# A change to a kernel

A Trainium2 kernel in raw Bass. Each change is traced through the code before it is run; then its result is given, and at the end why.

## The inputs

The reference program's inputs, by name, type and shape:

~~~text
x: float32 [2, 512, 128]
ctx_1024: float32 [2, 154, 128]
mask_BxS2_bk0: bool [2, 154]
mask_BxS_ik0: int32 [2, 512]
L0_xattn_Wq: float32 [32, 128]
L0_xattn_bq: float32 [32]
L0_xattn_Wk: float32 [32, 128]
L0_xattn_bk: float32 [32]
L0_xattn_Wo: float32 [128, 1024]
L0_xattn_bo: float32 [128]
L0_ffn_ln1_w: float32 [128]
L0_ffn_ln1_b: float32 [128]
L0_ffn_ln2_w: float32 [128]
L0_ffn_ln2_b: float32 [128]
L0_ffn_conv_w: float32 [128, 1, 3]
L0_ffn_attn_w: float32 [128, 384]
L0_ffn_proj_w: float32 [128, 128]
L0_ffn_router_w: float32 [128, 4]
L0_ffn_expert_wv: float32 [4, 128, 1024]
L0_ffn_expert_proj: float32 [4, 512, 128]
L1_xattn_Wq: float32 [128, 1024]
L1_xattn_Wkv: float32 [128, 2048]
L1_xattn_Wout: float32 [1024, 128]
L1_xattn_bout: float32 [128]
L1_ffn_Win: float32 [128, 64]
L1_ffn_bin_: float32 [64]
L1_ffn_W1: float32 [64, 16]
L1_ffn_b1: float32 [64, 16]
L1_ffn_W2: float32 [64, 16]
L1_ffn_b2: float32 [64]
L1_ffn_Wout: float32 [64, 128]
L1_ffn_bout: float32 [128]
~~~

## The kernel

This version passes the check below. Parts that the changes do not touch are left out, as marked.

~~~python
from contextlib import ExitStack
import numpy as np
import concourse.bass as bass
from concourse import mybir
F32 = mybir.dt.float32
BF16 = mybir.dt.bfloat16
I32 = mybir.dt.int32
U8 = mybir.dt.uint8
ALU = mybir.AluOpType
ACT = mybir.ActivationFunctionType
AX = mybir.AxisListType
P = 128
B, T, D = 2, 512, 128
QT = T // P
NT = B * QT
KEYS = 154
KM, KR = 128, 26
KPAD = 160
HA, HDA = 8, 4
HB, HDB = 16, 8
HC, HDC = 16, 64
GH = 8
BANK_HEADS = ((0, 3), (3, 6), (6, 8))
UW = GH * KEYS
# ... lines 25 to 31 left out
LEAST = -3.0e38
# ... lines 33 to 36 left out
SPLIT = 9 * HDB
# ... lines 38 to 53 left out
        self.t, self.at = tensor, 0
    def f32(self, cols, rows=P):
        a = self.t[0:rows, self.at:self.at + cols]
        self.at += cols
        return a
    def bf16(self, cols, rows=P):
        return self.f32(cols // 2, rows).bitcast(BF16)
def program(nc, t_in, out):
    ctx = ExitStack()
    with ctx:
        def sb(name, shape, dt=F32):
            return ctx.enter_context(nc.sbuf_tensor(name, shape, dt))
        def sem(name):
            return ctx.enter_context(nc.semaphore(name))
        X = sb("X", [P, NT, D])
# ... lines 69 to 72 left out
        HC2 = sb("HC2", [P, B, T])
        vec = sb("vec", [P, V_N])
        rowv = sb("rowv", [P, R_N, D])
        cst = sb("cst", [P, 3, P])
        cstb = sb("cstb", [P, 3, P], BF16)
        cossin = sb("cossin", [P, 2, T])
        ctxT = sb("ctxT", [P, B, KPAD])
# ... lines 80 to 88 left out
        mraw = sb("mraw", [P, 2, GH])
        umax = sb("umax", [P, 2, GH])
        usum = sb("usum", [P, 3, GH])
        urec = sb("urec", [P, 3, GH])
# ... lines 93 to 98 stand in the diff
        mx = sb("mx", [P, 2, NT])
        chosen = sb("chosen", [P, B, QT + 1, E], BF16)
        beforeb = sb("beforeb", [P, P], BF16)
# ... lines 102 to 124 left out
        cbias = sb("cbias", [P, D])
        aqkv = sb("aqkv", [P, 5, P])
        projw = sb("projw", [P, D])
# ... lines 128 to 142 stand in the diff
        yn = c.f32(QT * D).rearrange("p (t d) -> p t d", t=QT)
        yT = c.f32(T).rearrange("p (t q) -> p t q", t=QT)
        BIGW = 22016
# ... lines 146 to 150 left out
        K4 = c.f32(B * 2 * KEYS).rearrange("p (b j k) -> p b j k", b=B, j=2)
# ... lines 152 to 155 left out
        at = c.at
        wk4, wq4 = c.f32(P), c.f32(P)
        zeroA = big[:, at:c.at]
# ... lines 159 to 166 left out
        ks, qs = [], []
# ... lines 168 to 171 left out
        at = c.at
        qk = c.f32(2 * T).rearrange("p (s t) -> p s t", s=2)
        tsin = c.f32(2 * T).rearrange("p (s t) -> p s t", s=2)
        assert c.at <= at + 4 * T
        c.at = at
# ... lines 177 to 182 left out
        c.at = HB * T - E * FC * D
        pj = c.f32(E * FC * D).rearrange("p (e f d) -> p e f d", e=E, f=FC)
        c.at = HB * T
# ... lines 186 to 188 left out
        assert c.at <= 2 * HB * T
        c.at = 2 * HB * T
        XS = c.f32(SLOTS * D).rearrange("p (s d) -> p s d", s=SLOTS)
        assert c.at <= BIGW, c.at
        XST = [HC2[:].rearrange("p b t -> p (b t)"), HT[:].rearrange("p b t -> p (b t)")]
        c = Carve(big)
        c.at = 3 * UW + 4 * BLK * P
        sT = c.f32(B * T)
        RJ = c.f32(GH * B * T).rearrange("p (j t) -> p j t", j=GH)
        inner = c.f32(2 * B * T).rearrange("p (r t) -> p r t", r=2)
        assert c.at <= BIGW, c.at
        PS = ctx.enter_context(nc.psum_tensor("PS", [P, 8, 512], F32))
# ... lines 201 to 213 stand in the diff
                    yield "k", c
# ... lines 215 to 225 stand in the diff
        PREC = list(prec_jobs())
# ... lines 227 to 238 stand in the diff
                    at += 1
                banks = [ring[(at + j) % len(ring)] for j in range(1 + pair)]
                at += len(banks)
                FOLD_BANKS.append(banks)
                FOLD_AFTER.append(max(used.get(k, 0) for k in banks))
# ... lines 244 to 252 stand in the diff
        zeroed = sem("zeroed")
        onesb_ready = sem("onesb_ready")
        zeroedC = sem("zeroedC")
# ... lines 256 to 264 left out
        preC_mm, preC_act = sem("preC_mm"), sem("preC_act")
# ... lines 266 to 275 left out
        qkv_mm, qkv_read, v_ready, qk_ready, part_step = (sem(n) for n in (
# ... lines 277 to 281 left out
        s_mm, s_max = sem("s_mm"), sem("s_max")
        s1_mm, s1_max = sem("s1_mm"), sem("s1_max")
        m_part, m_turned, m_copied = sem("m_part"), sem("m_turned"), sem("m_copied")
# ... lines 285 to 292 left out
        slots_loaded = [[sem(f"slots_loaded{b}_{part}") for part in range(2)] for b in range(B)]
# ... lines 294 to 303 left out
        stored = sem("stored")
        own_dve = sem("own_dve")
        UNITS = {"A": NT, "C": 2 * NT}
# ... lines 307 to 312 stand in the diff
        T_BANK = {"A": 4, "C": 3}
        OUT_BANK = {"A": 7, "C": 6}
        SHIFTS = {"A": 2, "C": 3}
        Z_OWN, Z_CTX, Z_EARLY, Z_SLOT, Z_ALL = 1, 2, 5, 6, 13 + SLOTS
        PARTS = ((0, QT), (QT, NT - 1), (NT - 1, NT))
# ... lines 318 to 322 left out
        J_JOIN = GH - 2
        J_FIRST = 2
        J_EARLY1 = 6
# ... lines 326 to 360 stand in the diff
            return 4 if n >= NS - 2 else 5 - n % 2
# ... lines 362 to 368 stand in the diff
        @block.sync
        def _(sp):
            i = t_in
            sp.dma_start(ctxT[:, :, 0:KEYS], i["ctxT"]).then_inc(ld_a, 16)
            sp.dma_start(cst[:], i["consts"]).then_inc(ld_cst, 16)
# ... lines 374 to 378 left out
            sp.dma_start(mask_words, i["mask_keys"].to_broadcast([P, B * KEYS // 4])).then_inc(ld_mask, 16)
            sp.dma_start(vec[:], i["vec"]).then_inc(ld_vec, 16)
            sp.dma_start(rowv[:], i["rows"].unsqueeze(0).to_broadcast([P, R_N, D])).then_inc(ld_rows, 16)
# ... lines 382 to 384 left out
            sp.dma_start(wqT, i["C_WqT"].rearrange("(c p) d -> p c d", p=P)).then_inc(ld_c, 16)
            sp.dma_start(wout, i["C_Wout"].rearrange("(c p) o -> p c o", p=P)).then_inc(ld_c, 16)
            sp.dma_start(aqkv[:], i["B_qkv"].rearrange("p (s n) -> p s n", s=5)).then_inc(ld_b, 16)
            sp.dma_start(cossin[:], i["cossin"]).then_inc(ld_b, 16)
# ... lines 389 to 391 left out
            for b in range(B):
                sp.dma_start(scr_x[b].rearrange("(s p) d -> p s d", p=P),
                             zrow[:].unsqueeze(1).to_broadcast([P, SLOTS, D])).then_inc(slots_zeroed, 16)
# ... lines 395 to 399 left out
            for b in range(B):
                sp.dma_start(ks[b][SPLIT:SHIFT].rearrange("r h t -> r (h t)").rearrange("r (n p) -> r n p", p=P),
                             onesb[0:3].unsqueeze(1).to_broadcast([3, HB * T // P, P])).then_inc(ones_ready, 16)
            def store_maxima(c):
                b, g = divmod(c, HB // HG)
                sp.wait_ge(m_copied, c + 1)
# ... lines 406 to 408 left out
            for b in range(B):
                for a in range(3):
                    sp.wait_ge(part_ready[b], a + 1)
                    sp.dma_start(scr_qk[b, 1].rearrange("(x y d) h t -> y (d h) x t", x=3, y=3)[a],
                                 P3[:, 1, a, :].unsqueeze(1).to_broadcast([P, 3, T])).then_inc(scr_written[b], 16)
                    sp.dma_start(scr_qk[b, 0].rearrange("(x y d) h t -> x (d h) y t", x=3, y=3)[a],
                                 P3[:, 0, a, :].unsqueeze(1).to_broadcast([P, 3, T])).then_inc(scr_written[b], 16)
# ... lines 416 to 418 left out
                for g in range(HB // HG):
                    hs = slice(HG * g, HG * g + HG)
                    sp.dma_start(ks[b][0:SPLIT, hs, :], scr_qk[b, 1, :, hs, :]).then_inc(stack_ready[b][g], 16)
                    sp.dma_start(qs[b][0:SPLIT, hs, :], scr_qk[b, 0, :, hs, :]).then_inc(stack_ready[b][g], 16)
# ... lines 423 to 426 left out
            for b in range(B):
# ... lines 428 to 430 left out
                for part, (lo, hi) in enumerate(SLOT_PARTS):
                    sp.dma_start(XS[:, lo:hi], scr_x[b].rearrange("(s p) d -> p s d", p=P)[:, lo:hi]).then_inc(slots_loaded[b][part], 16)
# ... lines 433 to 435 left out
            for k, ((lo, hi), _) in enumerate(PIECES):
                sp.wait_ge(ffn_added, k + 1)
                sp.dma_start(out.rearrange("b (t p) d -> p (b t) d", p=P)[:, lo:hi, :], X[:, lo:hi, :]).then_inc(stored, 16)
            sp.wait_ge(stored, 16 * len(PIECES))
        @block.gpsimd
        def _(pool):
            pool.memset(onesb[:], 1.0).then_inc(onesb_ready, 1)
            pool.memset(zeroA, 0.0).then_inc(zeroed, 1)
            pool.memset(ctxT[:, :, KEYS:KPAD], 0.0).then_inc(zeroed, 1)
# ... lines 445 to 453 left out
            def unit_norms(st, between={}):
                for u in range(UNITS[st]):
# ... lines 456 to 462 left out
                    pool.tensor_tensor(pn[:, 0:GH * P].rearrange("p (h k) -> p h k", h=GH),
                                       Pt[u % 3][:, :, 0:KM], r.to_broadcast([P, GH, KM]), ALU.mult).then_inc(unit_norm[st], 1)
                    pool.tensor_tensor(pn[:, GH * P:BLK * P].rearrange("p (h k) -> p h k", h=GH)[:, :, 0:KR],
                                       Pt[u % 3][:, :, KM:KEYS], r.to_broadcast([P, GH, KR]), ALU.mult).then_inc(unit_norm[st], 1)
# ... lines 467 to 565 left out
        def _(dve):
            own = Own(dve, own_dve)
            tile = lambda n: slice(n, n + 1)
            def ln_stats(name, src, b, ready, tiles=None):
                ready()
                lo, hi = tiles or (b * QT, b * QT + QT)
# ... lines 572 to 584 left out
            def units_A(between={}):
# ... lines 586 to 588 left out
                for u in range(NT + 1):
                    if u < NT:
# ... lines 591 to 600 left out
                        for k in range(2):
                            m = umax[:, u % 2, 4 * k:4 * k + 4].rearrange("p (g j) -> p g j", j=2)
                            dve.scalar_tensor_tensor(
                                Pt[u % 3][:, 4 * k:4 * k + 4, :].rearrange("p (g j) k -> p g j k", j=2), s[:, 2 * k:2 * k + 2], LEAST,
                                m.unsqueeze(3).to_broadcast([P, 2, 2, KEYS]), ALU.max, ALU.subtract).then_inc(unit_shift["A"], 1)
# ... lines 606 to 618 left out
            def unit_shifts(u, bias):
# ... lines 620 to 623 left out
                for k, (h0, h1) in enumerate(BANK_HEADS):
                    s = PS[:, score_bank("C", u) + k, 0:(h1 - h0) * KEYS].rearrange("p (h k) -> p h k", h=h1 - h0)
                    dve.scalar_tensor_tensor(
                        Pt[u % 3][:, h0:h1, :], s, bias(u),
                        umax[:, u % 2, h0:h1].unsqueeze(2).to_broadcast([P, h1 - h0, KEYS]),
                        ALU.add, ALU.subtract).then_inc(unit_shift["C"], 1)
# ... lines 630 to 649 left out
            def add_tile(st, n):
                dve.wait_ge(tile_mm[st], n + 1)
                dve.tensor_tensor(X[:, n, :], PS[:, OUT_BANK[st], 0:D], X[:, n, :], ALU.add).then_inc(tile_added[st], 1)
            for b in range(B):
                ln_stats("a", X, b, lambda: dve.wait_ge(ld_x[b], 16))
# ... lines 655 to 668 left out
            dve.scalar_tensor_tensor(b4, own4[:, 0:1], s4, e4, ALU.mult, ALU.add).then_inc(s4_ready, 1)
            def keys_by_head():
                dve.wait_ge(k4_mm, 1)
                dve.wait_ge(ld_mask, 16)
                for j in range(2):
                    own(dve.tensor_scalar(K4[:, :, j, :], PS[:, 0, 0:B * KEYS].rearrange("p (b k) -> p b k", b=B),
                                          own4[:, 1:2], hm4[:, j:j + 1], ALU.add, ALU.mult))
                own.wait()
                for j in range(2):
                    dve.scalar_tensor_tensor(K4[:, :, j, :], masku, r4, K4[:, :, j, :], ALU.mult, ALU.add).then_inc(k4_ready, 1)
            def x_plus(b, row):
                s = slice(QT * b, QT * b + QT)
                own(dve.tensor_tensor(X[:, s, :], X[:, s, :], row.unsqueeze(1).to_broadcast([P, QT, D]), ALU.add))
# ... lines 682 to 685 left out
            def second_queries():
                dve.wait_ge(s4_ready, 1)
                dve.wait_ge(q4_mm, 2)
                dve.tensor_scalar(Q4[:, 1, :], PS[:, Q4_BANK[1], :], s4, b4, ALU.mult, ALU.add).then_inc(q4_ready, 1)
# ... lines 690 to 695 stand in the diff
                own(dve.tensor_scalar(rowbias[:], rowbias[:], -1.0, 1.0, ALU.mult, ALU.add))
                own.wait()
                own(dve.tensor_scalar(rowbias[:], rowbias[:], -MASK_NEG, None, ALU.mult))
            keys_by_head()
            ln_apply("a", X, XN, 1)
            dve.wait_ge(ln_norm["a"], NT)
            def ln_u_stats(b):
                ln_stats("u", X, b, lambda: dve.wait_ge(tile_added["A"], QT * b + QT))
            def ln_b_stats(b):
                ln_apply("u", X, U, b)
                ln_stats("b", U, b, lambda: dve.wait_ge(ln_norm["u"], QT * b + QT))
            def convolve(b):
# ... lines 708 to 710 left out
                o = HC2[:, b, :]
                own(dve.tensor_scalar(o, h[:, 0:T], vec[:, V_CONV:V_CONV + 1], None, ALU.mult))
                own.wait()
                own(dve.scalar_tensor_tensor(o, h[:, 1:T + 1], vec[:, V_CONV + 1:V_CONV + 2], o, ALU.mult, ALU.add))
                own.wait()
                dve.scalar_tensor_tensor(o, h[:, 2:T + 2], vec[:, V_CONV + 2:V_CONV + 3], o,
                                         ALU.mult, ALU.add).then_inc(conv_ready, 1)
            def rotate(b):
# ... lines 719 to 726 stand in the diff
            def split_first():
                dve.wait_ge(qk_ready, 1)
                dve.tensor_copy(P3[:, :, 0, :], qk).then_inc(part_ready[0], 1)
                dve.wait_ge(part_ready[0], 1)
                own(dve.tensor_tensor(qk, qk, P3[:, :, 0, :], ALU.subtract))
                own.wait()
                dve.tensor_copy(P3[:, :, 1, :], qk).then_inc(part_ready[0], 1)
                dve.wait_ge(part_ready[0], 2)
                dve.tensor_tensor(P3[:, :, 2, :], qk, P3[:, :, 1, :], ALU.subtract).then_inc(part_ready[0], 1)
# ... lines 736 to 743 left out
            add_rotated()
            split_first()
            ln_b_stats(1)
# ... lines 747 to 752 stand in the diff
                dve.wait_ge(s_mm, m + 1)
                dve.tensor_reduce(mB[:, 0, 2 * hp:2 * hp + 2, qt], PS[:, bank:bank + 2, 0:(qt + 1) * P],
                                  AX.X, ALU.max, negate=True).then_inc(s_max, 1)
            def ring_maximum(k):
# ... lines 757 to 767 stand in the diff
                    dve.wait_ge(y_turned, g + 1)
                dve.tensor_copy(yg[:, g, :], PS[:, AV_BANK, :]).then_inc(yg_ready, 1)
            def normalise_group(b, g):
                n = QT * b + g
                dve.wait_ge(y_turned, n + 1)
                yv = PS[:, GROUP_BANK[b][g], :].rearrange("p (t j m) -> p t j m", t=QT, j=4)
                r = rB[:, n % 2, :].rearrange("p (t j) -> p t j", t=QT)
                own(dve.reciprocal(r.unsqueeze(3), yv[:, :, :, HDB:HDB + 1]))
# ... lines 776 to 778 left out
                dve.tensor_tensor(yn[:].rearrange("p t (h d) -> p t h d", h=HB)[:, :, 4 * g:4 * g + 4, :], yv[:, :, :, 0:HDB],
                                  r.unsqueeze(3).to_broadcast([P, QT, 4, HDB]), ALU.mult).then_inc(y_norm, 1)
            def add_attention(b):
                dve.wait_ge(proj_mm, b + 1)
                s = slice(QT * b, QT * b + QT)
                dve.tensor_tensor(U[:, s, :], PS[:, PROJ_BANK[b], :].rearrange("p (t d) -> p t d", t=QT), U[:, s, :],
                                  ALU.add).then_inc(attn_added, 1)
# ... lines 786 to 789 left out
            def weigh_router():
# ... lines 791 to 793 left out
                dve.tensor_scalar(rw2[:], rw[:], vec[:, V_LN2W:V_LN2W + 1], None, ALU.mult).then_inc(rw2_ready, 1)
                dve.tensor_scalar(ln2b[:], ones[:], vec[:, V_LN2B:V_LN2B + 1], None, ALU.mult).then_inc(rw2_ready, 1)
            def centre_router():
                dve.wait_ge(rw2_mm, 1)
                dve.wait_ge(rw2_ready, 2)
                dve.scalar_tensor_tensor(rwc[:], PS[:, LN_BANK, 0:E], -1.0 / D, rw2[:], ALU.mult, ALU.add).then_inc(rwc_ready, 1)
                dve.tensor_copy(lbias[:], PS[:, LN_BANK, E:2 * E]).then_inc(rwc_ready, 1)
            def route(b):
# ... lines 802 to 805 left out
                dve.tensor_tensor(lg[:, 3, s], L, rstd[:, s].unsqueeze(2).to_broadcast([P, QT, E]), ALU.mult).then_inc(routed, 1)
# ... lines 807 to 844 left out
            def weigh_last():
                dve.wait_ge(ld_d, 64)
                for j in range(GH):
                    dve.tensor_scalar(WW[:, j, :], wout2[:], vec[:, V_W2 + j:V_W2 + j + 1], None, ALU.mult).then_inc(ww_ready, 1)
                dve.tensor_scalar(b2r[:], ones[0:M1, :], vec[0:M1, V_B2:V_B2 + 1], None, ALU.mult).then_inc(b2_ready, 1)
            def bias_last():
                dve.wait_ge(cb_mm, 1)
                dve.tensor_tensor(cbias[:], PS[:, LN_BANK, CB_AT:CB_AT + D], rowv[:, R_BOUT2, :], ALU.add).then_inc(cb_ready, 1)
# ... lines 853 to 855 left out
            def gates(n):
# ... lines 857 to 860 left out
                dve.tensor_tensor(G[:, n % 2], sg[:, n % 2], PS[:, 2 * (n % 2) + 1, :], ALU.mult).then_inc(g_ready, 1)
# ... lines 862 to 865 left out
            def add_experts(b):
                dve.wait_ge(gathered[b], 16 * QT)
                s = slice(QT * b, QT * b + QT)
                dve.tensor_tensor(X[:, s, :], X[:, s, :], XN[:, s, :], ALU.add).then_inc(moe_added, 1)
            for m in range(M0):
                maximum(m)
            for s in range(2 * 16):
# ... lines 873 to 875 left out
                if s < M_STEPS:
# ... lines 877 to 882 left out
                    centre_router()
                elif s == S_TAIL + 2:
                    add_attention(0)
# ... lines 886 to 893 stand in the diff
                elif s == S_CB + 1:
                    bias_last()
                if s < M_STEPS:
# ... lines 897 to 903 left out
            for n in range(NS):
# ... lines 905 to 917 left out
                elif n == N_LNC:
                    add_experts(0)
                    ln_stats("c", X, 0, lambda: dve.wait_ge(moe_added, 1))
# ... lines 921 to 925 left out
            def ln_c_stats():
                add_experts(1)
                ln_stats("c", X, 1, lambda: dve.wait_ge(moe_added, B))
# ... lines 929 to 937 left out
            units_C(row_bias, {
# ... lines 939 to 941 left out
                2 * QT + 3: lambda: ln_stats("d", X, 0, lambda: dve.wait_ge(tile_added["C"], QT)),
                2 * QT + 5: ln_d_first})
            def sum_inner(b, js):
                def part(i):
# ... lines 946 to 960 left out
            def add_last(pieces):
                for k in pieces:
                    (lo, hi), bank = PIECES[k]
                    dve.wait_ge(ffn_mm, k + 1)
                    dve.tensor_tensor(X[:, lo:hi, :], PS[:, bank, 0:(hi - lo) * D].rearrange("p (t d) -> p t d", d=D),
                                      X[:, lo:hi, :], ALU.add).then_inc(ffn_added, 1)
            add_tile("C", NT - 2)
            ln_stats("d", X, 1, lambda: dve.wait_ge(tile_added["C"], NT - 1), PARTS[1])
# ... lines 969 to 972 left out
            ln_stats("d", X, 2, lambda: dve.wait_ge(tile_added["C"], NT), PARTS[2])
# ... lines 974 to 981 left out
        def _(act):
            def copy(dst, src, scale=1.0):
                return act.activation(dst, src, ACT.Copy, scale=scale)
            def ln_out(name, dst, w=None, bias=None, seqs=range(B)):
                for b in seqs:
                    act.wait_ge(ln_turned[name], b + 1)
                    bank = LN_B_BANK[b] if name == "b" else LN_BANK
                    if w is None:
                        copy(dst[:, b, :], PS[:, bank, :]).then_inc(ln_T[name], 1)
# ... lines 991 to 1010 left out
            def copy_A(m0, m1):
                for m in range(m0, m1):
                    kind, b, k = PREA[m]
                    bank = 4 + m % 3
                    act.wait_ge(preA_mm, m + 1)
                    if kind == "vw":
                        copy(vwAm[:, b, 512 * k:512 * k + 512], PS[:, bank, :]).then_inc(preA_act, 1)
                    else:
                        copy(vwAr[:, b].rearrange("p g o -> p (g o)"), PS[:, bank, 0:2 * D]).then_inc(preA_act, 1)
            def first_queries():
                act.wait_ge(s4_ready, 1)
                act.wait_ge(q4_mm, 1)
                act.activation(Q4[:, 0, :], PS[:, Q4_BANK[0], :], ACT.Identity, scale=s4, bias=b4).then_inc(q4_ready, 1)
            def copy_C(n0, n1):
# ... lines 1025 to 1042 stand in the diff
                    else:
                        copy(XN[:, QT * i:QT * i + QT, :].rearrange("p t d -> p (t d)"), PS[:, bank, :]).then_inc(preC_act, 1)
            x_t = t_in["x"].rearrange("b (t p) d -> p b t d", p=P)
            for b in range(B):
                act.dma_start(X[:, QT * b:QT * b + QT, :], x_t[:, b]).then_inc(ld_x[b], 16)
# ... lines 1048 to 1055 left out
            def second_gap():
                ln_out("b", HT[:, :, 2:T + 2], *ln1, seqs=(0,))
                copy_C(F_UNIT[0], F_UNIT[1])
            units("A", {0: lambda: copy_A(2, len(PREA)), NT: lambda: copy_C(0, F_UNIT[0]), NT + 1: second_gap})
            copy_C(F_UNIT[1], F_LN)
            ln_out("b", HT[:, :, 2:T + 2], *ln1, seqs=(1,))
            def values(b):
                v = vaug[:, b].rearrange("p t h m -> p (t h) m")
                copy(v[:, :, 0:HDB], XN[:, QT * b:QT * b + QT, :].rearrange("p t (h d) -> p (t h) d", h=HB)).then_inc(v_ready, 1)
                copy(v[:, :, HDB:HDB + 1], ones[:, 0:QT * HB].unsqueeze(2)).then_inc(v_ready, 1)
            def no_values(b):
                v = vaug[:, b].rearrange("p t h m -> p (t h) m")
                copy(v[:, :, HDB + 1:32], ones[:, 0:32 - HDB - 1].unsqueeze(1).to_broadcast([P, QT * HB, 32 - HDB - 1]),
                     0.0).then_inc(v_ready, 1)
            def copy_maxima(c):
                act.wait_ge(m_turned, c + 1)
                if c >= 2:
                    act.wait_ge(m_ready[c % 2], 16 * 3 * (c // 2))
                copy(nm3[:, c % 2], PS[0:3 * HG * QT, LN_BANK, M_AT:M_AT + P]).then_inc(m_copied, 1)
            copy_C(F_LN, F_LATE)
# ... lines 1076 to 1084 stand in the diff
            ln2 = (vec[:, V_LN2W:V_LN2W + 1], vec[:, V_LN2B:V_LN2B + 1])
            def slots_out(b, part):
                lo, hi = SLOT_PARTS[part]
                act.wait_ge(slot_turned, len(SLOT_PARTS) * b + part + 1)
                act.activation(XST[b][:, lo * P:hi * P], PS[:, slot_bank(b, part), 0:(hi - lo) * P], ACT.Identity,
# ... lines 1090 to 1097 left out
            def copy_weights(n, halves=range(2)):
                if n >= 2:
                    act.wait_ge(val_mm, n - 1)
                for half in halves:
                    copy(WS[:, n % 2, half * FF:half * FF + FF],
                         wv_flat[:, bass.ds(expert_of[n] * (2 * FF) + half * FF, FF)]).then_inc(w_ready, 1)
            for n in range(B * 4 * QT * 2):
# ... lines 1105 to 1116 left out
                if n == 2 * S_VAUG:
                    act.wait_ge(preC_act, N_PREC)
# ... lines 1119 to 1153 left out
            def ln_d_out(b):
                lo, hi = PARTS[b]
                act.wait_ge(ln_turned["d"], b + 1)
                copy(XT[:].rearrange("p b t -> p (b t)")[:, lo * P:hi * P], PS[:, LN_BANK, 0:(hi - lo) * P]).then_inc(ln_T["d"], 1)
            def inner_input(b):
                lo, hi = PARTS[b]
# ... lines 1160 to 1184 left out
        def _(pe):
            def mm(o, lhsT, rhs, start=True, stop=True):
                return pe.matmul(o, lhsT, rhs, start=start, stop=stop)
# ... lines 1188 to 1191 left out
            def turn(name, src, seqs=range(B)):
                for b in seqs:
                    bank = LN_B_BANK[b] if name == "b" else LN_BANK
# ... lines 1195 to 1238 left out
            def units_A(between):
                for u in range(NT + 3):
                    if u < NT:
# ... lines 1242 to 1245 left out
                        for g in range(4):
                            r = slice(32 * g, 32 * g + 32)
                            mm(PS[:, g, 0:2 * KEYS], Q4[r, b, t * P:t * P + P], K4[r, b]).then_inc(scores_mm["A"], 1)
# ... lines 1249 to 1257 left out
            def units_C(kk, vwm, vwr, between, scored):
                n_u, per = UNITS["C"], PER["C"]
                for u in range(1, n_u + 3):
                    if u < n_u:
# ... lines 1262 to 1265 left out
                        for k, (h0, h1) in enumerate(BANK_HEADS):
                            w = (h1 - h0) * KEYS
                            at = hg * UW + h0 * KEYS
# ... lines 1269 to 1273 left out
                            mm(o, XT[:, b, t * P:t * P + P], kk[:, b, at:at + w]).then_inc(scores_mm["C"], 1)
# ... lines 1275 to 1288 left out
            def fold_A(m0, m1):
                for m in range(m0, m1):
                    kind, b, k = PREA[m]
                    bank = 4 + m % 3
# ... lines 1293 to 1295 left out
                    if kind == "vw":
                        i = mm(PS[:, bank, :], ctxT[:, b, 0:KM], woT[:, 512 * k:512 * k + 512])
                    else:
                        for h in range(HA):
                            g, j = divmod(h, 4)
                            i = mm(PS[32 * j:32 * j + 32, bank, g * D:g * D + D], ctxT[:, b, KM:KPAD],
                                   woT[:, h * D:h * D + D])
                    i.then_inc(preA_mm, 1)
            def queries_A(b):
                pe.wait_ge(wq_ready, 1)
                pe.wait_ge(ln_T["a"], b + 1)
                mm(PS[:, Q4_BANK[b], :], wq4, XT[:, b, :]).then_inc(q4_mm, 1)
# ... lines 1308 to 1322 stand in the diff
                    elif kind in ("vw", "vr"):
                        after = max(after, 1 + PREC.index(("v", 2 * i[0] + 1)))
                    if after:
                        pe.wait_ge(preC_act, after)
                    if kind == "k":
                        q = mm(PS[:, bank, 0:B * KEYS], wkC[:, i * P:i * P + P], ctxT[:, :, 0:KEYS])
                    elif kind == "v":
# ... lines 1330 to 1348 stand in the diff
                        for t in range(QT):
                            q = mm(PS[:, bank, t * P:t * P + P], HC2[:, i, t * P:t * P + P], aqkv[:, 4, :])
                    q.then_inc(preC_mm, 1)
# ... lines 1352 to 1355 left out
            mm(PS[:, 0, 0:B * KEYS], wk4, ctxT[:, :, 0:KEYS]).then_inc(k4_mm, 1)
# ... lines 1357 to 1371 left out
            def second_gap():
                turn("b", XN, (0,))
                fold_C(F_UNIT[0], F_UNIT[1])
            units_A({0: first_gap, 1: folds_A, NT: lambda: fold_C(0, F_UNIT[0]), NT + 1: second_gap})
            def queries_keys(b):
                pe.wait_ge(conv_ready, b + 1)
# ... lines 1378 to 1384 stand in the diff
            turn("b", XN, (1,))
            fold_C(F_LN, F_QKV[1])
# ... lines 1387 to 1400 stand in the diff
                    pe.wait_ge(y_norm, c - 2)
                elif c == 6:
                    pe.wait_ge(attn_added, 1)
# ... lines 1404 to 1421 stand in the diff
                b, n = divmod(m, 32)
                hp, qt = divmod(n, QT)
                w = (qt + 1) * P
                if n % M_CHUNK == 0:
                    pe.wait_ge(stack_ready[b][n // M_CHUNK], 32)
                if k < 2:
                    pe.wait_ge(s_max, M0)
                else:
                    pe.wait_ge(s1_max, k - 1)
                for at, j in enumerate(heads):
                    i = scores_of(b, 2 * hp + j, qt, PS[:, ring_bank(k), at * w:at * w + w])
                i.then_inc(s1_mm, 1)
            late = F_LATE
            for m in range(M0):
                scores_for_maximum(m)
                if m in M_FOLDS:
# ... lines 1438 to 1441 left out
            def outputs(s):
# ... lines 1443 to 1448 left out
                if s == 0:
                    pe.wait_ge(v_ready, 3)
                    pe.wait_ge(preC_act, N_PREC)
# ... lines 1452 to 1459 left out
            def turn_group(b, g):
                pe.wait_ge(yg_ready, 4 * b + g + 1)
                if b:
                    if g < 2:
                        pe.wait_ge(s1_max, len(RING))
                    else:
                        pe.wait_ge(y_norm, 4 + g - 1)
                else:
                    pe.wait_ge(m_copied, g + 3)
# ... lines 1469 to 1484 left out
            def sum_router():
                pe.wait_ge(rw2_ready, 2)
                mm(PS[:, LN_BANK, 0:E], ones[:], rw2[:])
                mm(PS[:, LN_BANK, E:2 * E], ln2b[:], rw[:]).then_inc(rw2_mm, 1)
            def turn_sums(b):
                pe.wait_ge(attn_added, b + 1)
                if b == 0:
                    pe.wait_ge(m_copied, 7)
# ... lines 1493 to 1510 left out
            def turn_slots(b, part):
                lo, hi = SLOT_PARTS[part]
                pe.wait_ge(slots_loaded[b][part], 16)
# ... lines 1514 to 1647 left out
            def turn_d(b):
                lo, hi = PARTS[b]
# ... lines 1650 to 1656 left out
            def inner_input(b):
                lo, hi = PARTS[b]
# ... lines 1659 to 1698 left out
def _consts():
    i = np.arange(P)
    later = i[None, :] > i[:, None]
    return np.ascontiguousarray(np.stack([np.eye(P), np.where(later, NEG, 0.0), np.where(later.T, NEG, 0.0)], 1), np.float32)
def _layout(a):
# ... lines 1704 to 1708 left out
    for half in range(2):
# ... lines 1710 to 1722 left out
    turned = np.roll(by_dim, -(HDB // 2), axis=0)
# ... lines 1724 to 1747 left out
~~~

## The check

Each version is built for the chip and then run in the instruction-level simulator with its race detector on. The run must end, and the outputs must be finite and agree with the reference within bounds. A version can fail by a data race, a semaphore race, a deadlock, NaN or inf, wrong values, a read of memory that it has not written, or a refusal by the build. The simulator fills memory that was never written with NaN and refuses most reads of bytes that still belong to an earlier tile.

## Change 1, to the kernel above

~~~diff
--- before.py
+++ after.py
@@ -93,6 +93,7 @@
         mB = sb("mB", [P, B, HB, QT])
         mp = sb("mp", [P, 2, 3, HG * QT], BF16)
         mr = sb("mr", [P, HG * QT])
+        later = sb("later", [P, T], BF16)
         nm3 = sb("nm3", [3 * HG * QT, 2, P], BF16)
         rB = sb("rB", [P, 2, HB])
         lg = sb("lg", [P, 4, NT, E])
@@ -128,15 +129,15 @@
         kkC = sb("kkC", [P, B, HC * KEYS])
         vwCm = sb("vwCm", [P, B, HC * D])
         vwCr = sb("vwCr", [P, B, HC // 4, D])
-        cw = sb("cw", [P, 7168])
+        cw = sb("cw", [P, 7632])
         c = Carve(cw)
         wkC = c.f32(HC * HDC)
         wvC = c.f32(HC * HDC)
         wqT = c.f32(HC * HDC).rearrange("p (c d) -> p c d", c=8)
         wout = c.f32(HC * D // 2).rearrange("p (c o) -> p c o", c=8)
         kT = c.f32(2 * B * KEYS).rearrange("p (r n) -> p r n", r=2)
-        vT = c.f32(4 * B * KPAD).rearrange("p (r n) -> p r n", r=4)
-        assert c.at <= 7168
+        vT = c.f32(8 * B * KPAD).rearrange("p (r n) -> p r n", r=8)
+        assert c.at <= 7632
         c = Carve(cw)
         vaug = c.f32(B * QT * HB * 32).rearrange("p (b t h m) -> p b t h m", b=B, t=QT, h=HB)
         yg = c.f32(4 * T).rearrange("p (g q) -> p g q", g=4)
@@ -201,13 +202,13 @@
         scr_qk = nc.dram_tensor("scr_qk", (B, 2, SPLIT, HB, T), BF16, kind="Internal").ap()
         scr_x = [nc.dram_tensor(f"scr_x{b}", (SLOTS * P, D), F32, kind="Internal").ap() for b in range(B)]
         scr_y = [nc.dram_tensor(f"scr_y{b}", (SLOTS * P, D), F32, kind="Internal").ap() for b in range(B)]
-        F_UNIT = (3, 5)
+        F_UNIT = (3, 6)
         F_QKV = (10, 33)
+        F_WIDE = 9
         F_LN = 27
-        F_LATE = 34
-        F_MAX = 40
-        M_FOLDS = range(2, 18, 2)
-        M_CHUNK0 = 13
+        F_LATE = 33
+        M_FOLDS = range(2, 11)
+        M_CHUNK0 = 11
         def prec_jobs():
             for c in range(HC // 2 + 1):
                 if c < HC // 2:
@@ -215,11 +216,7 @@
                     yield "v", c
                 if c >= 1:
                     yield "kk", c - 1
-                if c in (2, 4):
-                    for b in range(B):
-                        yield "vw", (c // 2 - 1, b)
-                        yield "vr", (c // 2 - 1, b)
-            for g in (2, 3):
+            for g in range(HC // 4):
                 for b in range(B):
                     yield "vw", (g, b)
                     yield "vr", (g, b)
@@ -227,12 +224,14 @@
         for b in range(B):
             PREC.insert(F_QKV[b], ("xv", b))
         N_PREC = len(PREC)
+        F_KV = 1 + PREC.index(("kk", HC // 2 - 1))
+        assert len(M_FOLDS) == N_PREC - F_LATE
         FOLD_BANKS, FOLD_AFTER = [], []
         def fold_banks():
             used, at = {}, 0
             for n, (kind, _) in enumerate(PREC):
-                ring = (0, 1, 2) if n < F_LATE else (6, 7)
-                if n == F_LATE:
+                ring = (0, 1, 2) if n < F_WIDE else (0, 1, 2, 3) if n < F_LATE else (4, 7)
+                if n in (F_WIDE, F_LATE):
                     at = 0
                 pair = kind in ("kk", "vw")
                 if pair and at % len(ring) == len(ring) - 1:
@@ -244,9 +243,6 @@
                 for k in banks:
                     used[k] = n + 1
         fold_banks()
-        def fold_out(n, cols):
-            lo = FOLD_BANKS[n][0]
-            return PS[:, lo:lo + 2, 0:cols]
         ld_x = [sem(f"ld_x{b}") for b in range(B)]
         ld_a, ld_wq, ld_wo, ld_mask, ld_vec, ld_cst, ld_rows, ld_c, ld_b, ld_moe, ld_d = (sem(n) for n in (
             "ld_a", "ld_wq", "ld_wo", "ld_mask", "ld_vec", "ld_cst", "ld_rows", "ld_c", "ld_b", "ld_moe", "ld_d"))
@@ -307,6 +303,7 @@
         PER = {"A": 1, "C": 2}
         LN_BANK = 7
         HALVES = (slice(0, 64), slice(64, P))
+        QKV_BANK = ((3, 4, 5, 6), (5, 6, 4, 7))
         R_AT, R_COLS = 64, (QT + 1) * E
         Q4_BANK = (2, 7)
         LN_B_BANK = (3, LN_BANK)
@@ -326,35 +323,35 @@
         J_EARLY = 4
         J_LATE = 7
         J_DIRECT = 3
-        AV_BANK = 6
-        GROUP_BANK = ((7, 7, 7, 7), (4, 5, 4, 5))
+        AV_BANK = 4
+        GROUP_BANK = ((7, 7, 7, 7), (6, 5, 6, 5))
         LOGIT_BANK = (7, 6)
         PROJ_BANK = (7, 5)
         CB_AT, M_AT = P, 3 * P
-        M0 = 20
-        M_STEPS = 22
+        M0 = 16
+        M_STEPS = 24
         M_CHUNK = 2 * HG
         N_CHUNK = B * HB // HG
-        S_CHUNK = (None, 0, 3, 7, 11, 15, 20, 23)
-        S_SPLIT = {2: 2, 6: 3, 10: 4, 14: 5}
+        S_CHUNK = (None, 0, 4, 8, 12, 16, 20, 24)
+        S_SPLIT = {3: 2, 7: 3, 11: 4, 15: 5}
         S_VAUG = 2
         S_TAIL = 18
         S_LN = 21
-        S_CB = 26
-        S_RANK = 24
-        S_COPY = 27
+        S_CB = 27
+        S_RANK = 25
+        S_COPY = 28
         SLOT_PARTS = ((0, QT), (QT, SLOTS))
         N_ROUTE, N_LNC, N_UNIT = 1, SLOTS + 3, NS - 1
         U_LNC, U_LND = 2 * QT - 1, 2 * QT + 6
         PREA = [(kind, b, k) for b in range(B) for kind, k in (("vw", 0), ("vw", 1), ("vr", 0))]
         def first_bank(m):
-            return (0, 2, 4)[(m - M0) % 3]
+            return (0, 2, 5)[(m - M0) % 3] if m else 2
         RING = []
         for m in range(M0, 64):
             RING += [(m, (0, 1))] if m % QT < QT // 2 else [(m, (0,)), (m, (1,))]
         assert len(RING) == 3 * M_STEPS
         def ring_bank(k):
-            return 4 + k % 2
+            return 5 + k % 2
         def ring_done(c):
             return sum(m < M_CHUNK * (c + 1) for m, _ in RING)
         def y_bank(n):
@@ -362,7 +359,7 @@
         def score_bank(st, u):
             return 5 if st == "C" and u == 0 else 0
         def slot_bank(b, part):
-            return (6 if b else 4) if part else LN_BANK
+            return 6 if part else LN_BANK
         ident = cst[:, 0, :]
         identb, mask_qk, mask_kq = cstb[:, 0, :], cstb[:, 1, :], cstb[:, 2, :]
         block = ctx.enter_context(nc.Block())
@@ -690,6 +687,9 @@
             def bf16_constants():
                 dve.tensor_scalar(beforeb[:], cst[:, 1, :], 0.0, None, ALU.is_lt).then_inc(consts_ready, 1)
                 dve.tensor_copy(cstb[:], cst[:]).then_inc(consts_ready, 1)
+                own(dve.tensor_copy(later[:, T - P:T], cst[:, 1, :]))
+                own(dve.tensor_scalar(later[:, 0:T - P].rearrange("p (n k) -> p n k", k=P),
+                                      cst[:, 0, :].unsqueeze(1).to_broadcast([P, QT - 1, P]), 0.0, None, ALU.mult))
             def row_biases():
                 own(dve.tensor_copy(rowbias[:], maskx[:]))
                 own.wait()
@@ -719,8 +719,9 @@
                 dve.wait_ge(ld_b, 64)
                 for s in range(2):
                     dve.wait_ge(qkv_mm, 4 * b + 2 * s + 2)
-                    dve.tensor_tensor(qk[:, s], PS[:, 3 + 2 * s, :], cossin[:, 0], ALU.mult).then_inc(qkv_read, 1)
-                    dve.tensor_tensor(tsin[:, s], PS[:, 4 + 2 * s, :], cossin[:, 1], ALU.mult).then_inc(qkv_read, 1)
+                    at, turned = QKV_BANK[b][2 * s:2 * s + 2]
+                    dve.tensor_tensor(qk[:, s], PS[:, at, :], cossin[:, 0], ALU.mult).then_inc(qkv_read, 1)
+                    dve.tensor_tensor(tsin[:, s], PS[:, turned, :], cossin[:, 1], ALU.mult).then_inc(qkv_read, 1)
             def add_rotated():
                 dve.wait_ge(qkv_read, 4)
                 dve.tensor_tensor(qk, qk, tsin, ALU.add).then_inc(qk_ready, 1)
@@ -747,6 +748,10 @@
             ln_apply("b", U, XN, 1)
             convolve(1)
             rotate(1)
+            def masked_maximum(b, h, qt, scores):
+                w = (qt + 1) * P
+                return dve.tensor_tensor_reduce(scores, scores, later[:, T - w:T], -1.0, -LEAST, ALU.add, ALU.min,
+                                                mB[:, b, h, qt:qt + 1])
             def maximum(m):
                 hp, qt = divmod(m, QT)
                 bank = first_bank(m)
@@ -757,11 +762,11 @@
                 m, heads = RING[k]
                 b, n = divmod(m, 32)
                 hp, qt = divmod(n, QT)
-                h, w = 2 * hp + heads[0], (qt + 1) * P
+                w = (qt + 1) * P
                 dve.wait_ge(s1_mm, k + 1)
-                dve.tensor_reduce(mB[:, b, h:h + len(heads), qt],
-                                  PS[:, ring_bank(k), 0:len(heads) * w].rearrange("p (j w) -> p j w", w=w),
-                                  AX.X, ALU.max, negate=True).then_inc(s1_max, 1)
+                for at, j in enumerate(heads):
+                    i = masked_maximum(b, 2 * hp + j, qt, PS[:, ring_bank(k), at * w:at * w + w])
+                i.then_inc(s1_max, 1)
             def copy_outputs(b, g):
                 dve.wait_ge(av_step, QT * (4 * b + g + 1))
                 if b:
@@ -886,8 +891,8 @@
                     ln_m(0)
                 elif s == S_TAIL + 5:
                     route(0)
+                elif s == M_STEPS + 1:
                     normalise_group(1, 0)
-                elif s == S_RANK:
                     weigh_last()
                 elif s == S_RANK + 1:
                     place_rows(0)
@@ -1025,18 +1030,23 @@
                 for n in range(n0, n1):
                     kind, i = PREC[n]
                     act.wait_ge(preC_mm, n + 1)
-                    bank = FOLD_BANKS[n][0]
+                    bank, last = FOLD_BANKS[n][0], FOLD_BANKS[n][-1]
                     if kind == "k":
                         copy(kT[:, i % 2, :], PS[:, bank, 0:B * KEYS], float(HDC) ** -0.5).then_inc(preC_act, 1)
                     elif kind == "v":
-                        copy(vT[:, i % 4, :], PS[:, bank, 0:B * KPAD]).then_inc(preC_act, 1)
+                        copy(vT[:, i, :], PS[:, bank, 0:B * KPAD]).then_inc(preC_act, 1)
                     elif kind == "kk":
                         copy(kkC[:, :, 2 * i * KEYS:(2 * i + 2) * KEYS].rearrange("p b (j k) -> p j b k", j=2),
-                             fold_out(n, B * KEYS).rearrange("p j (b k) -> p j b k", b=B)).then_inc(preC_act, 1)
+                             PS[:, bank:last + 1, 0:B * KEYS].rearrange("p j (b k) -> p j b k", b=B)).then_inc(preC_act, 1)
                     elif kind == "vw":
                         g, b = i
-                        copy(vwCm[:, b, 512 * g:512 * g + 512].rearrange("p (c j o) -> p j c o", c=2, j=2),
-                             fold_out(n, 2 * D).rearrange("p j (c o) -> p j c o", c=2)).then_inc(preC_act, 1)
+                        o = vwCm[:, b, 512 * g:512 * g + 512].rearrange("p (c j o) -> p j c o", c=2, j=2)
+                        if last == bank + 1:
+                            q = copy(o, PS[:, bank:last + 1, 0:2 * D].rearrange("p j (c o) -> p j c o", c=2))
+                        else:
+                            for j in range(2):
+                                q = copy(o[:, j], PS[:, FOLD_BANKS[n][j], 0:2 * D].rearrange("p (c o) -> p c o", c=2))
+                        q.then_inc(preC_act, 1)
                     elif kind == "vr":
                         g, b = i
                         copy(vwCr[:, b, g, :], PS[:, bank, 0:D]).then_inc(preC_act, 1)
@@ -1076,9 +1086,8 @@
             act.wait_ge(preC_act, F_LATE)
             values(0)
             no_values(0)
-            copy_C(F_LATE, F_MAX)
+            copy_C(F_LATE, N_PREC)
             copy_maxima(0)
-            copy_C(F_MAX, len(PREC))
             def turn_outputs(b):
                 act.wait_ge(yT_mm, b + 1)
                 copy(yT[:].rearrange("p t q -> p (t q)"), PS[:, LN_BANK, :]).then_inc(yT_ready, 1)
@@ -1308,15 +1317,16 @@
             def fold_C(n0, n1):
                 for n in range(n0, n1):
                     kind, i = PREC[n]
-                    bank = FOLD_BANKS[n][0]
+                    banks = FOLD_BANKS[n]
+                    bank = banks[0]
                     if n == 0:
                         pe.wait_ge(ld_c, 64)
                         pe.wait_ge(unit_shift["A"], SHIFTS["A"] * NT)
-                    if n == F_LATE:
+                    elif n == F_WIDE:
+                        pe.wait_ge(qkv_read, 4)
+                    elif n == F_LATE:
                         pe.wait_ge(ln_T["b"], B)
                         pe.wait_ge(qkv_read, 4 * B)
-                    if n == F_MAX:
-                        pe.wait_ge(m_copied, 1)
                     after = FOLD_AFTER[n]
                     if kind == "kk":
                         after = max(after, 1 + PREC.index(("k", i)))
@@ -1330,19 +1340,19 @@
                         q = mm(PS[:, bank, 0:B * KPAD], wvC[:, i * P:i * P + P], ctxT[:])
                     elif kind == "kk":
                         for j, half in enumerate(HALVES):
-                            q = mm(PS[:, FOLD_BANKS[n][j], 0:B * KEYS], wqT[half, i, :], kT[half, i % 2, :])
+                            q = mm(PS[:, banks[j], 0:B * KEYS], wqT[half, i, :], kT[half, i % 2, :])
                     elif kind == "vw":
                         g, b = i
                         for c in range(2):
                             for j, half in enumerate(HALVES):
-                                q = mm(PS[:, FOLD_BANKS[n][j], c * D:c * D + D],
-                                       vT[half, (2 * g + c) % 4, b * KPAD:b * KPAD + KM], wout[half, 2 * g + c, :])
+                                q = mm(PS[:, banks[j], c * D:c * D + D],
+                                       vT[half, 2 * g + c, b * KPAD:b * KPAD + KM], wout[half, 2 * g + c, :])
                     elif kind == "vr":
                         g, b = i
                         for c in range(2):
                             for j, half in enumerate(HALVES):
                                 s = 32 * (2 * c + j)
-                                q = mm(PS[s:s + 32, bank, 0:D], vT[half, (2 * g + c) % 4, b * KPAD + KM:b * KPAD + KPAD],
+                                q = mm(PS[s:s + 32, bank, 0:D], vT[half, 2 * g + c, b * KPAD + KM:b * KPAD + KPAD],
                                        wout[half, 2 * g + c, :])
                     else:
                         pe.wait_ge(conv_ready, i + 1)
@@ -1378,7 +1388,7 @@
                 if b:
                     pe.wait_ge(qkv_read, 4 * b)
                 for s in range(4):
-                    mm(PS[:, 3 + s, :], aqkv[:, s, :], HC2[:, b, :]).then_inc(qkv_mm, 1)
+                    mm(PS[:, QKV_BANK[b][s], :], aqkv[:, s, :], HC2[:, b, :]).then_inc(qkv_mm, 1)
             pe.wait_ge(ld_b, 64)
             queries_keys(0)
             fold_C(F_UNIT[1], F_LN)
@@ -1387,14 +1397,13 @@
             queries_keys(1)
             fold_C(F_QKV[1], F_LATE)
             pe.wait_ge(preC_act, F_LATE)
-            pe.wait_ge(qkv_read, 4 * B)
             pe.wait_ge(consts_ready, 2)
             def turn_maxima(c):
                 pe.wait_ge(m_part, 3 * (c + 1))
                 if c == 0:
-                    pe.wait_ge(preC_act, F_MAX)
+                    pe.wait_ge(preC_act, N_PREC)
                 elif c == 1:
-                    pe.wait_ge(preC_act, N_PREC)
+                    pe.wait_ge(m_copied, 1)
                 elif c == 2:
                     pe.wait_ge(rwc_ready, 2)
                 elif c <= 5:
@@ -1404,18 +1413,23 @@
                 elif c == 7:
                     pe.wait_ge(routed, 1)
                 mm(PS[0:3 * HG * QT, LN_BANK, M_AT:M_AT + P], mp[:, c % 2].rearrange("p a n -> p (a n)"), identb).then_inc(m_turned, 1)
-            def scores_of(b, h, qt, o):
+            def scores_of(b, h, qt, o, stop=True):
                 w = (qt + 1) * P
-                mm(o, qs[b][0:SPLIT, h, qt * P:w], ks[b][0:SPLIT, h, 0:w], stop=False)
-                return mm(o[:, w - P:w], identb, mask_qk, start=False)
+                return mm(o, qs[b][0:SPLIT, h, qt * P:w], ks[b][0:SPLIT, h, 0:w], stop=stop)
             def scores_for_maximum(m):
                 hp, qt = divmod(m, QT)
                 if m % M_CHUNK == 0:
                     pe.wait_ge(stack_ready[0][m // M_CHUNK], 32)
-                if m >= 3:
+                if m == 2:
+                    pe.wait_ge(s_max, 1)
+                elif m == 3:
+                    pe.wait_ge(qkv_read, 4 * B)
+                elif m >= 4:
                     pe.wait_ge(s_max, m - 2)
                 for j in range(2):
-                    i = scores_of(0, 2 * hp + j, qt, PS[:, first_bank(m) + j, 0:(qt + 1) * P])
+                    o = PS[:, first_bank(m) + j, 0:(qt + 1) * P]
+                    scores_of(0, 2 * hp + j, qt, o, stop=False)
+                    i = mm(o[:, qt * P:], identb, mask_qk, start=False)
                 i.then_inc(s_mm, 1)
             def ring_scores(k):
                 m, heads = RING[k]
~~~

### Trace

1. Hunks in order.
   - New `later` [P,512] BF16 (1024 B per partition).
   - `cw` 7168 to 7632 columns; `vT` goes from 4 to 8 slots.
   - `F_UNIT`, `F_WIDE`, `F_LATE`=33, `M_FOLDS`, `M_CHUNK0`; all vw/vr jobs move to the end of `PREC`.
   - Fold rings (0,1,2), (0..3), (4,7); `fold_out` removed.
   - `QKV_BANK` added.
   - `AV_BANK` 4, `GROUP_BANK[1]` (6,5,6,5), `M0` 16, `M_STEPS` 24, shifted `S_*`, `first_bank`, `ring_bank` 5/6, `slot_bank` 6.
   - DVE: two writes of `later`, `rotate` banks, `masked_maximum`, a moved `normalise_group(1, 0)`.
   - ACT: `copy_C` vw path, merged copies.
   - PE: waits in `fold_C`, `queries_keys`, `turn_maxima`, `scores_of`, `scores_for_maximum`.

2. Job list. k, v and kk give 24 jobs, vw/vr 16, so 40, plus two xv inserts: `N_PREC`=42. `xv0` sits at 10, kk7 at 24, vw(0,0) at 25, vr(1,1) at 32, `xv1` at 33, vw(2,0) at 34. `len(M_FOLDS)`=9=42-33, so the assert holds. RING: m=16..63 is 48 scores; half give one entry and half two, so 24+48=72=3*24, and that assert holds too.

3. `cw` in columns. wkC, wvC, wqT and wout take 4*1024=4096, kT 616, vT 8*2*160=2560, total 7272, below 7632. The second carve: vaug 0..4096, yg to 6144, yn to 6656, yT to 7168. Does anything in it land on a live `vT` (4712..7272)? `outputs` waits `preC_act, N_PREC` at s=0, and yg follows `av_step`, so every vT reader is finished. `values(0)` writes vaug[0], columns 0..2048, over wkC and wvC, whose last reader is before job 24; ACT has waited `preC_act, F_LATE`. vaug[1] covers wqT and wout; `if n == 2 * S_VAUG` waits `N_PREC`. The extra 2880 B of SBUF cannot be placed in a total, since many allocations are left out.

4. Fold banks. Jobs 0..8 rotate in 0,1,2; from 9 in 0..3. A pair at the last ring position is skipped forward, so early pairs are adjacent, as `PS[:, bank:last + 1, ...]` needs. Late: job 33 gets bank 4; job 34 has at=1, skips, gets (4,7); 35 gets 4; 36 skips to (4,7). There `last == bank + 1` is false, and two copies go by `FOLD_BANKS[n][j]` with `o[:, j]` of shape [P,c,o], matching PE's columns c*D. Only the second increments; the PSUM page calls the ScalarE queue strict FIFO, so the count follows both copies. `FOLD_AFTER` carries reuse within a bank.

5. Is bank 3 free at job 9? `queries_keys(0)` puts results in 3,4,5,6 and is issued before `fold_C(6, 27)`. Job 9 waits `qkv_read, 4`, which `rotate(0)` gives. DVE reaches `rotate(0)` before `ln_b_stats(1)`, and conv 0 needs only the turn in `second_gap`, so PE waiting at 9 holds nothing that DVE needs. The second QKV uses (5,6,4,7): 4..6 are guarded by `qkv_read, 4`, and 7 by conv 1, which needs `ln_out` from bank 7. Jobs 33 on wait `qkv_read, 4 * B`, freeing 4 and 7.

6. First maxima. m=0 takes (2,3); m=1: (1-16)%3=0, (0,1); m=2: (2,3) with `s_max, 1`; m=3: (5,6) with `qkv_read, 8`; m=4: (0,1) with `s_max, 2`, so m=1 was read. m=15 takes (5,6). Banks 0..3 are free of folds by `pe.wait_ge(preC_act, F_LATE)`. The removed `qkv_read` wait before the loop: m=0..2 touch no bank of `QKV_BANK[1]`. Ring entries 0 and 1 in 5 and 6 wait `s_max, M0`; k=2 waits `s1_max, 1`. This closes.

7. `masked_maximum`. in0 and out are the same fp32 PSUM slice, in1 BF16 SBUF: one PSUM tensor input, 4-byte output, legal under the PSUM page's rules. Is the sign right? With scale -1 the stream is -(score+mask); min from +3e38 gives minus the maximum, as `negate=True` gave. `later[:, T-w:T]` is w-128 zeros followed by the triangle, whose `NEG` is rounded to BF16 just as in `mask_qk`. The Trainium skill does not say how this op orders its scale.

8. Who writes `later` first? `bf16_constants`, through two `own` calls on disjoint columns, from `cst`, already read there. A same-engine read needs a semaphore (the VectorE page warns so); `own.wait()` occurs many times before the ring, for instance in `split_first`, if Own counts every call; its class is left out.

9. Two heads in one ring bank: each is now a single `start=True, stop=True` matmul, so clearing bits destroys no partial sum. The last matmul and the last reduction carry the increments; the PSUM page makes matmuls complete in program order and DVE strict FIFO.

10. Chunks. With chunk size 8, chunk 2 needs 12 ring entries, steps 0..3; `S_CHUNK[2]`=4. Chunk 7 needs 72, steps 0..23, at s=24. The split at s=3 requires the entries of step 3 itself, where earlier s=2 needed only steps 0 and 1. Its place within the step is left out; a split after the step's ring work is satisfied. `turn_maxima(0)` waits for 42 fold copies, and the folds end at m=10, before `M_CHUNK0`=11. `turn_maxima(7)` waits `routed, 1`, given at s=23.

11. `turn_group(1, 0)` writes bank 6 after `s1_max, len(RING)`=72, safe for the ring. It must be issued after step 23's scores; its issue step is left out. DVE consumes it at `M_STEPS + 1`=25, so nothing on DVE blocks the ring earlier.

12. `slot_bank(0, 1)` is now 6, also `GROUP_BANK[1][0]` and `LOGIT_BANK[1]`. It was 4, equally a group bank, so only the pair with the logits of sequence 1 is new. Whether PE orders those two through `slot_turned`, `routed` and the slot copies is in lines left out. A bank collision is possible, but not shown.

13. Balance: the printed counts, banks and aliases agree. The riskiest visible new access is the in-place PSUM write, closed by `s1_mm` before it and `s1_max` after it. Residual risk lies in bank 6 shared by slots and logits, and in issue steps that are left out. The forecast is a pass.

Verdict before the run: it passes the check (chance of passing: 63 in 100).

### Result

The version passed the check. It also gave the right result on a Trainium2 chip.

## Why change 1 passed

A near version failed with a data race:

~~~text
PsumBankConflict: PSUM bank conflict (core 0): DVE READ(PS) and the earlier PE WRITE(PS) both use PSUM bank 5, partitions 0-31, and nothing orders them: the earlier instruction is PE instruction #340 and engine DVE is only synchronized with PE instructions through #332.
Prior Instruction I-3140 :  PE Matmult out=[dt.float32@PS_set+2688:[[4096, 128], [1, 128]]] in=[dt.bfloat16@cstb_set+128:[[384, 128], [1, 128]], dt.bfloat16@cstb_set:[[384, 128], [1, 128]]] start_tensor_calc=False stop_tensor_calc=True tile_size=(128, 128) tile_position=(0, 0) 
[cut]
~~~

From that version to this one:

~~~diff
--- before.py
+++ after.py
@@ -329,16 +329,16 @@
         PROJ_BANK = (7, 5)
         CB_AT, M_AT = P, 3 * P
-        M0 = 20
-        M_STEPS = 22
+        M0 = 16
+        M_STEPS = 24
         M_CHUNK = 2 * HG
         N_CHUNK = B * HB // HG
-        S_CHUNK = (None, 0, 3, 7, 11, 15, 20, 23)
-        S_SPLIT = {2: 2, 6: 3, 10: 4, 14: 5}
+        S_CHUNK = (None, 0, 4, 8, 12, 16, 20, 24)
+        S_SPLIT = {3: 2, 7: 3, 11: 4, 15: 5}
         S_VAUG = 2
         S_TAIL = 18
         S_LN = 21
-        S_CB = 26
-        S_RANK = 24
-        S_COPY = 27
+        S_CB = 27
+        S_RANK = 25
+        S_COPY = 28
         SLOT_PARTS = ((0, QT), (QT, SLOTS))
         N_ROUTE, N_LNC, N_UNIT = 1, SLOTS + 3, NS - 1
@@ -892,6 +892,6 @@
                 elif s == S_TAIL + 5:
                     route(0)
+                elif s == M_STEPS + 1:
                     normalise_group(1, 0)
-                elif s == S_RANK:
                     weigh_last()
                 elif s == S_RANK + 1:
~~~

The easiest break was the bank of the first maxima. This change drops the `pe.wait_ge(qkv_read, 4 * B)` that stood before the score loop, and `scores_for_maximum` now waits for 8 reads only at `m == 3`. So m=0 and 1 must avoid `QKV_BANK[1]`, which is (5, 6, 4, 7); m=2 waits for `s_max, 1` first. With `M0 = 16`, `first_bank` gives bases 2, 0, 2, then 5 at m=3, exactly where the wait stands.

The near version had `M0 = 20`. There (1-20)%3 is 2, so m=1 wrote (5, 6) with no such wait. The message fits: 2688 = 5*512 + 128 is bank 5, column 128, which is where the mask matmul of qt=1 starts (`o[:, qt * P:]`). The DVE reader is likely `rotate(1)`, s=0: its `qkv_mm` wait for 6 covers the second QKV matmul, plausibly #332. Two more QKV matmuls, four of m=0 and two of m=1 then reach #340. Of the differing lines, `M0` is the one that moves this bank.

The deciding rule, that two engines may not touch one bank and quadrant unordered, is in the message and the Trainium skill's PSUM page. Before the change, the dropped wait protected these banks.

The trace in hindsight. The forecast was right. Step 6 decided it: it ran `first_bank` for m=0 to 4 and found m=3 as the first in (5, 6), under `qkv_read, 8`. One clause is false: step 12 says that only the pair with the logits of sequence 1 is new on bank 6, but `slot_bank` no longer looks at `b` for part 1, so the second slot parts of both sequences now share bank 6, where they had 4 and 6 before. The other steps hold against the printed lines. Step 13 named the in-place PSUM write as riskiest; the near run shows the bank phase of step 6 was at least as delicate. Steps 5, 8, 10, 11 and 12 rested partly on left-out lines: the place of `rotate(0)`, the Own class, the split within its step, the issue of `turn_group`, and bank 6 between slots and logits. The pass shows that no fault was flagged there under the check, including the operand order doubted in step 7; the chip run gave the right result as well.

To carry over. When a wait moves from before a loop to a fixed iteration, compute the PSUM bank of every earlier iteration, including the phase that a constant such as `M0` gives the rotation, and check that none is still being read.
